# A change to a kernel

A Trainium2 kernel in Tile. Each change is traced through the code before it is run; then its result is given, and at the end why.

## The inputs

The reference program's inputs, by name, type and shape:

~~~text
x: float32 [6250, 128]
src: int32 [100000]
dst: int32 [100000]
edge_type_32: int32 [100000]
node_type_16: int32 [6250]
L0_gnn_Wk: float32 [2, 16, 128, 128]
L0_gnn_Wq: float32 [2, 16, 128, 128]
L0_gnn_Wv: float32 [2, 16, 128, 128]
L0_gnn_Wa: float32 [2, 16, 128, 128]
L0_gnn_Watt: float32 [2, 8, 32, 16, 16]
L0_gnn_Wmsg: float32 [2, 8, 32, 16, 16]
L0_gnn_pri: float32 [2, 8, 32]
L0_gnn_skip: float32 [2, 16]
L0_gnn_ln_g: float32 [2, 128]
L0_gnn_ln_b: float32 [2, 128]
L0_gnn_ff_w: float32 [128, 128]
L0_gnn_ff_b: float32 [128]
~~~

## The kernel

This version passes the check below. Parts that the changes do not touch are left out, as marked.

~~~python
from contextlib import ExitStack
import concourse.bass as bass
import concourse.tile as tile
from concourse import mybir
from concourse.bass import ds
from concourse.masks import make_identity
from concourse._compat import with_exitstack
F32 = mybir.dt.float32
BF16 = mybir.dt.bfloat16
I32 = mybir.dt.int32
U32 = mybir.dt.uint32
AF = mybir.ActivationFunctionType
ALU = mybir.AluOpType
AX = mybir.AxisListType
PSUM = bass.MemoryType.PSUM
DRAM = bass.MemoryType.DRAM
P = 128
J = 17
BIG = 1.0e30
LN_EPS = 1e-5
SB = 4
NC = 4
# ... lines 23 to 32 stand in the diff
    import math
    gone = P * (1.0 - (1.0 - 1.0 / types) ** (n // P))
    low, high = [0], [0]
    for t in range(1, types):
        share = t / types
        mean = pad + n * share - gone * min(t, AHEAD)
        dev = math.sqrt(n * share * (1 - share))
        low.append(max(0, int((mean - 5.0 * dev) // P) * P))
        high.append(int(mean + 5.0 * dev) + 1)
    assert n / types + pad + 5.0 * math.sqrt(n / types) <= width
    left = n + pad - AHEAD * (gone - 5.0 * math.sqrt(P / 4.0) / 2.0)
    return low, high, -(-int(left) // P)
@with_exitstack
def kernel_body(
    ctx: ExitStack,
    tc: tile.TileContext,
    x: bass.AP,
    src: bass.AP,
    dst: bass.AP,
    etype: bass.AP,
    ntype: bass.AP,
    Wk: bass.AP,
    Wq: bass.AP,
    Wv: bass.AP,
    Wa: bass.AP,
    Watt: bass.AP,
    Wmsg: bass.AP,
    pri: bass.AP,
    skip: bass.AP,
    ln_g: bass.AP,
    ln_b: bass.AP,
    ff_w: bass.AP,
    ff_b: bass.AP,
    out: bass.AP,
):
    nc = tc.nc
    N, D = out.shape
    NP = x.shape[0]
    NT = NP // P
    EC = src.shape[1]
    NCH = EC // J
    L, TY, _, _ = Wk.shape
    _, H, RT, HS, _ = Watt.shape
    HP = H // 2
    TG = RT // 16
    TC = TY // NC
    LOW = bins_of_degrees(P * EC / N)
    CB, MB = len(OWN_SLOTS), len(MIXED_SLOTS)
    KB = list(OWN_SLOTS) * NC + list(MIXED_SLOTS)
    NB = len(KB)
# ... lines 83 to 88 stand in the diff
    NO = [sum(KB[:b]) for b in range(NB)]
    RK = (KB[TOP] - OWN) // REST
    assert KB[TOP] == OWN + RK * REST and RK * REST * H <= P and REST == 2
    PAD = P * EC + P
    STB0 = 4
    NEAR = 64
    assert D == P and H * HS == D and H == 8 and HS == 16 and EC % J == 0 and NP > N and L == 2
    assert max(KB) * H + P <= 512 and max(KB) <= P and min(KB) >= CH and NR >= NP and NB <= P and TY == NC * TC
    WIN = SB * P
    LO, HI, NS = windows_of_types(N, NP - N, TY, WIN)
    assert NS <= NT
    WC = max(HI[t] - LO[t] for t in range(TY)) + WIN
    WB = -(-WC // P)
    assert AHEAD <= SB and AHEAD <= TY and WC >= SB * P
    keep = ctx.enter_context(tc.tile_pool(name="keep", bufs=1))
    wts = ctx.enter_context(tc.tile_pool(name="wts", bufs=1))
    dram = ctx.enter_context(tc.tile_pool(name="dram", bufs=1, space=DRAM))
    tabs = [dram.tile([(NR if l else NP) * RT, 2 * D], F32, name=f"tab{l}") for l in range(L)]
    kvs = dram.tile([PAD, 1], I32, name="kvs")
    typed = dram.tile([NB, P], BF16, name="typed")
    hqx = dram.tile([NR, 3 * D], F32, name="hqx")
    hqd, xrd = hqx[:, :2 * D], hqx[:, 2 * D:]
    qrd = dram.tile([NR, D], F32, name="qrd")
    ident = keep.tile([P, P], F32, name="ident")
    make_identity(nc, ident)
    ell = keep.tile([P, KS], I32, name="ell")
    neg = keep.tile([P, sum(KB)], BF16, name="neg")
    rows_of = keep.tile([P, P], F32, name="rows_of")
    node_of = keep.tile([P, P], F32, name="node_of")
    nth = keep.tile([P, RK], F32, name="nth")
    degr = keep.tile([P, NB], F32, name="degr")
    nonempty = keep.tile([P, NB], F32, name="nonempty")
    start = keep.tile([P, NB], I32, name="start")
    node = keep.tile([P, NB], I32, name="node")
    row2 = keep.tile([P, TG, NB], I32, name="row2")
    alpha = keep.tile([P, L, NB], F32, name="alpha")
    beta = keep.tile([P, L, NB], F32, name="beta")
    over = keep.tile([1, 1], I32, name="over")
    deepest = keep.tile([1, 1], I32, name="deepest")
    tyr = keep.tile([NB, P], BF16, name="tyr")
    all_rows = keep.tile([NB, P], BF16, name="all_rows")
# ... lines 130 to 142 left out
    def load_typed(to, w, queue=nc.scalar):
        return queue.dma_start(to, w.rearrange("t d o -> d t o"))
    by_type = bd.rearrange("p a t c -> p (a t c)")
    assert 2 * RT <= P and H * HS * HS == 2 * RT * 2 * HS
# ... lines 147 to 159 left out
    def spread_edge_weights(by_e):
        nc.vector.tensor_scalar(prit, prit, 1.0 / float(HS) ** 0.5, None, op0=ALU.mult)
# ... lines 162 to 187 left out
    def superblocks_of_slots(many):
# ... lines 189 to 196 left out
        def sums(cut):
            at = [sum(cut[:j]) for j in range(len(cut))]
            return [(i0, k) for i0, k in zip(at, cut)]
# ... lines 200 to 232 left out
    def masked(pool, types, ntb, hT, n):
        for t in types:
            xm = pool.tile([P, SB * P], F32, name="xm", bufs=TC)
            on.vector.scalar_tensor_tensor(xm[:, :n], ntb[:, :n], float(t), hT[:, :n],
# ... lines 237 to 272 left out
    def table_block(pool, ps_pool, kT, vT, i, share, bufs, store, take=None, spare=None):
# ... lines 274 to 296 left out
    pp = prep.enter_context(tc.tile_pool(name="prep", bufs=1))
# ... lines 298 to 320 left out
    rowf = pp.tile([P, 1], F32, name="rowf")
    nc.gpsimd.iota(colf, pattern=[[1, P]], base=0, channel_multiplier=0,
                   allow_small_or_imprecise_dtypes=True)
    nc.gpsimd.iota(rowf, pattern=[[0, 1]], base=0, channel_multiplier=1,
# ... lines 325 to 338 left out
    for t in range(TY):
        nc.gpsimd.memset(base_t[:, 0, t:t + 1], float(LO[t] + 1))
        nc.gpsimd.memset(base_t[:, 1, t:t + 1], float(HI[t] - LO[t]))
# ... lines 342 to 344 left out
    for j in range(BINS):
        if j == 0 or rooms[j] != rooms[j - 1]:
            nc.gpsimd.memset(caps[:, j:], float(rooms[j]))
# ... lines 348 to 360 left out
    nc.vector.tensor_scalar(above, colf, rowf, None, op0=ALU.is_gt)
# ... lines 362 to 379 left out
    nc.vector.tensor_reduce(firstmost, toward, axis=AX.X, op=ALU.max)
    ahead_f = pp.tile([P, AHEAD], F32, name="ahead_f")
    nc.vector.tensor_scalar(ahead_f, firstmost, -float(P), rowend, op0=ALU.mult, op1=ALU.add)
    ahead = pp.tile([P, AHEAD], I32, name="ahead")
    nc.vector.tensor_scalar(ahead, ahead_f, float(NP - 1), None, op0=ALU.min)
    xa = tp.tile([P, SB, D], F32, name="xg", bufs=2)
    for e in range(AHEAD):
        nc.gpsimd.indirect_dma_start(
            out=xa[:, e, :], out_offset=None, in_=x,
            in_offset=bass.IndirectOffsetOnAxis(ap=ahead[:, e:e + 1], axis=0))
# ... lines 390 to 395 left out
    for tg in range(TG):
        nc.vector.tensor_scalar(ahead_rows[:, tg], ahead_f, float(TG), float(tg),
# ... lines 398 to 403 left out
    nc.vector.tensor_scalar(below, colf, rowf, None, op0=ALU.is_lt)
# ... lines 405 to 417 left out
    def put0(st, rows_of_piece):
        put = nc.gpsimd.indirect_dma_start(
            out=tabs[0].rearrange("(n t) c -> n (t c)", t=16),
            out_offset=bass.IndirectOffsetOnAxis(ap=rows_of_piece, axis=0),
            in_=st.rearrange("p t c -> p (t c)"), in_offset=None,
# ... lines 423 to 477 left out
    nc.vector.tensor_reduce(place, got_t.rearrange("p (t i) -> p i t", t=TY), axis=AX.X, op=ALU.add)
# ... lines 479 to 488 left out
    assert nowhere * P >= NP
    cold = pp.tile([P, NT], BF16, name="cold")
    nc.vector.tensor_scalar(cold, colf[:, :NT], -float(nowhere), None, op0=ALU.add)
    inv_ps = pps.tile([P, 2, NS], F32, name="ps")
    cuts = [NT * c // 3 for c in range(4)]
    assert cuts[1] <= cuts[3] - cuts[2]
    for c0, i0 in enumerate(cuts[:3]):
# ... lines 496 to 505 left out
        nc.vector.tensor_scalar(col1[:, :k, 1], col1[:, :k, 1], rowf, None, op0=ALU.mult)
# ... lines 507 to 514 left out
    nc.vector.tensor_scalar(inv2, inv_ps[:, 0], float(P), float(nowhere * P),
# ... lines 516 to 519 left out
    nc.vector.tensor_scalar(inv, place2, float(NP - 1), None, op0=ALU.min)
# ... lines 521 to 525 left out
    def fetch(t):
# ... lines 527 to 529 left out
        for i in range(n):
            nc.gpsimd.indirect_dma_start(
                out=xg[:, i, :], out_offset=None, in_=x,
                in_offset=bass.IndirectOffsetOnAxis(ap=inv[:, old + i:old + i + 1], axis=0))
# ... lines 534 to 539 left out
    nc.vector.tensor_reduce(nfalls[:, 0:1], falls, axis=AX.X, op=ALU.add)
    lowest = pp.tile([P, 1], F32, name="lowest")
    nc.vector.tensor_copy(lowest, dsti[:, 0:1])
    nc.vector.tensor_scalar(nfalls[:, 1:2], dsti[:, EC - 1:], lowest, None, op0=ALU.subtract)
    nc.vector.tensor_scalar(nfalls[:, 1:2], nfalls[:, 1:2], float(NEAR), None, op0=ALU.is_ge)
# ... lines 545 to 547 left out
    nc.vector.scalar_tensor_tensor(kvi, srci, float(RT), eti, op0=ALU.mult, op1=ALU.add)
# ... lines 549 to 553 left out
    for tg in range(TG):
        nc.vector.tensor_scalar(rows1[:, tg], place2, float(TG), float(tg),
# ... lines 556 to 560 left out
    nc.vector.tensor_tensor(first_t[:, 0], runs[:, :, 0], cnts[:, :, 0], op=ALU.subtract)
    nc.vector.tensor_tensor(odd_t[:, 1], runs[:, :, NT - 1], first_t[:, 0], op=ALU.subtract)
    many_left = pp.tile([P, 1], F32, name="many_left")
    nc.vector.tensor_scalar(many_left, runs[:, TY - 1, NT - 1:], float(NS * P + 1), None,
# ... lines 565 to 577 left out
    def settled():
        nc.vector.tensor_tensor(first_t[:, 0], first_t[:, 0], base_t[:, 0], op=ALU.subtract)
# ... lines 580 to 583 left out
        nc.vector.tensor_scalar(odd_t[:, 1], odd_t[:, 1], float(WIN), None, op0=ALU.is_gt)
        nc.vector.tensor_reduce(odd, odd_t.rearrange("p a t -> p (a t)"), axis=AX.X, op=ALU.max)
        nc.vector.tensor_tensor(odd, odd, many_left, op=ALU.max)
        nc.vector.tensor_copy(nti, ntf)
        for i in range(2):
            nc.vector.tensor_scalar(is_row[:, i:i + 1], rowf, float(i), -1.0, op0=ALU.is_equal,
                                    op1=ALU.mult)
    def ordered(got, deg):
# ... lines 592 to 601 left out
        nc.vector.tensor_tensor(ptr, ptr, tot, op=ALU.subtract)
# ... lines 603 to 632 left out
    def degrees(got):
        rel = pp.tile([P, EC + NEAR], F32, name="rel", tag="lo")
        nc.vector.tensor_scalar(rel[:, :EC], dsti, lowest, None, op0=ALU.subtract)
        nc.vector.tensor_scalar(rel[:, EC:], colf[:, :NEAR], -1.0, float(NEAR - 1),
# ... lines 637 to 644 left out
        at = sums[:, 3 * NEAR:5 * NEAR].rearrange("p (a c) -> p a c", a=2)
        nc.vector.tensor_copy(at, parts)
# ... lines 647 to 653 left out
        nc.vector.memset(ends[:, 0:1], float(EC))
        nc.vector.tensor_tensor_scan(ends[:, 1:], near, near, float(EC), op0=ALU.min, op1=ALU.min)
        whole = pp.tile([P, NEAR], I32, name="whole")
        nc.vector.tensor_tensor(whole, ends[:, :NEAR], ends[:, 1:], op=ALU.subtract)
        part = pp.tile([P, 2, NEAR], I32, name="part")
        nc.vector.tensor_single_scalar(part[:, 0], whole, P - 1, op=ALU.bitwise_and)
        nc.vector.tensor_tensor(part[:, 1], whole, part[:, 0], op=ALU.subtract)
# ... lines 661 to 663 left out
        def counts(c0):
            sl = slice(c0, c0 + SB)
            ol = pp2.tile([P, SB, P], BF16, name="ol", tag="oc")
            nc.vector.tensor_tensor(
                ol, at[:, 0, sl].unsqueeze(2).to_broadcast([P, SB, P]),
                colf.unsqueeze(1).to_broadcast([P, SB, P]), op=ALU.is_equal)
            oh = pp2.tile([P, SB, NT], BF16, name="oh", tag="rh", bufs=1)
            nc.vector.tensor_tensor(
                oh, at[:, 1, sl].unsqueeze(2).to_broadcast([P, SB, NT]),
# ... lines 673 to 694 left out
        nc.vector.tensor_tensor(deg_far, deg_far, deg, op=ALU.subtract)
# ... lines 696 to 700 left out
    with tc.If(unsorted > 0):
# ... lines 702 to 708 left out
        with tc.For_i(0, EC, 1) as j:
# ... lines 710 to 715 left out
            nc.gpsimd.indirect_dma_start(
                out=c0, out_offset=None, in_=cnt[:],
                in_offset=bass.IndirectOffsetOnAxis(ap=pair[:, 0:1], axis=0))
# ... lines 719 to 725 left out
            nc.vector.tensor_reduce(n_same, same, axis=AX.X, op=ALU.add)
            n_prior = pp.tile([P, 1], F32, name="n_prior")
            nc.vector.tensor_reduce(n_prior, prior, axis=AX.X, op=ALU.add)
# ... lines 729 to 737 left out
            nc.vector.tensor_scalar(spare, rowf, float(NP), None, op0=ALU.add)
            nc.vector.tensor_tensor(df, df, spare, op=ALU.subtract)
            nc.vector.tensor_tensor(df, df, last, op=ALU.mult)
            to = pp.tile([P, 1], I32, name="to")
            nc.vector.tensor_tensor(to, df, spare, op=ALU.add)
            nc.gpsimd.indirect_dma_start(
                out=cnt[:], out_offset=bass.IndirectOffsetOnAxis(ap=to[:, 0:1], axis=0),
                in_=c1, in_offset=None)
            nc.gpsimd.indirect_dma_start(
                out=order[:], out_offset=bass.IndirectOffsetOnAxis(ap=pos[:, 0:1], axis=0),
                in_=pair, in_offset=None)
# ... lines 749 to 754 left out
    for r in range(N * RT, NR * RT, P):
        n = min(P, NR * RT - r)
        nc.sync.dma_start(tabs[1][r:r + n, :], zeros[:n])
    with tc.manual_schedule(engines={mybir.EngineType.Pool, *engines}):
        def rank_order():
# ... lines 760 to 763 left out
            nc.vector.tensor_scalar(real, nodef, float(N), None, op0=ALU.is_lt)
# ... lines 765 to 769 left out
            nc.vector.tensor_scalar(key, deg, float(LOW), 0.0, op0=ALU.subtract, op1=ALU.max)
            nc.vector.tensor_scalar(key, key, float(BINS - 1), float(BINS - 1),
                                    op0=ALU.min, op1=ALU.subtract)
            nc.vector.scalar_tensor_tensor(key, clsi, float(BINS), key,
                                           op0=ALU.mult, op1=ALU.subtract)
            none = pp.tile([P, NT], F32, name="none")
            nc.vector.tensor_scalar(none, real, -1.0, -float(NR + P), op0=ALU.add, op1=ALU.mult)
# ... lines 777 to 796 left out
            def classes(of):
                return of.rearrange("p (c j) -> p c j", c=NC)
            nc.vector.tensor_copy(many, row_ps)
            for c in range(NC):
# ... lines 801 to 804 left out
            nc.vector.tensor_tensor(classes(placed)[:, :, 1:], classes(upto)[:, :, 1:],
                                    classes(upto)[:, :, :BINS - 1], op=ALU.subtract)
            nc.vector.scalar_tensor_tensor(limits, cls, float(CB * P), upto,
# ... lines 808 to 813 left out
            nc.vector.tensor_tensor(parti[:, 1], placedi, parti[:, 0], op=ALU.subtract)
# ... lines 815 to 819 left out
            past = pp.tile([P, BINS, NC], F32, name="pastkeys")
            nc.vector.tensor_tensor(past.rearrange("p j c -> p c j"), classes(many),
                                    classes(placed), op=ALU.subtract)
# ... lines 823 to 825 left out
            nc.vector.tensor_scalar(full, upto[:, P - 1:P], float(MB * P), None, op0=ALU.is_gt)
# ... lines 827 to 829 left out
            nc.vector.tensor_tensor(pastf, upto, pastf, op=ALU.subtract)
            shifts = placed
            nc.vector.scalar_tensor_tensor(classes(shifts), past.rearrange("p j c -> p c j"),
                                           float(MIXED0), classes(limits),
                                           op0=ALU.add, op1=ALU.subtract)
# ... lines 835 to 837 left out
            room = pp.tile([P, NT], F32, name="past")
            seen = None
            for i0, k in superblocks(NT):
# ... lines 841 to 852 left out
                nc.vector.tensor_reduce(here, oc[:, :k].rearrange("p k c -> p c k"), axis=AX.X,
# ... lines 854 to 859 left out
                for got, what in ((move, shifts), (room, limits)):
# ... lines 861 to 863 left out
                    nc.vector.tensor_reduce(got[:, i0:i0 + k], to[:, :k], axis=AX.X, op=ALU.add)
# ... lines 865 to 867 left out
                nc.vector.tensor_reduce(rank[:, i0:i0 + k], to[:, :k], axis=AX.X, op=ALU.add)
                yield
            nc.vector.scalar_tensor_tensor(move, rank, 0.0, move, op0=ALU.is_ge, op1=ALU.mult)
            nc.vector.tensor_tensor(rank, rank, room, op=ALU.add)
            nc.vector.tensor_tensor(rank, rank, move, op=ALU.add)
            nc.vector.tensor_tensor(rank, rank, nodef, op=ALU.subtract)
# ... lines 874 to 929 left out
            nc.vector.tensor_tensor_scan(upto, ones[:, :NB], gaps[:, 1], float(N + 1),
                                         op0=ALU.mult, op1=ALU.add)
            nc.vector.tensor_tensor(upto, upto, gaps[:, 1], op=ALU.subtract)
# ... lines 933 to 936 left out
            for tg in range(TG):
                nc.vector.tensor_scalar(row2[:, tg], meta[:, 0], float(TG), float(tg - TG),
                                        op0=ALU.mult, op1=ALU.add)
            some = pp.tile([P, NB], I32, name="some")
            nc.vector.tensor_scalar(some, meta[:, 0], -1.0, float(NP - 1),
# ... lines 942 to 951 left out
            for i0, k in superblocks(NB):
                for b in range(i0, i0 + k):
                    nc.gpsimd.indirect_dma_start(
                        out=ell[:, KO[b]:KO[b] + (OWN if b == TOP else KB[b])], out_offset=None,
                        in_=kvs[:],
                        in_offset=bass.IndirectOffsetOnAxis(ap=start[:, b:b + 1], axis=0))
                    nc.vector.tensor_scalar(neg[:, NO[b]:NO[b] + KB[b]], colf[:, :KB[b]],
                                            degr[:, b:b + 1], -BIG, op0=ALU.is_ge, op1=ALU.mult)
# ... lines 960 to 965 left out
                for i in range(k):
                    nc.gpsimd.indirect_dma_start(
                        out=xr[:, i, :], out_offset=None, in_=x,
                        in_offset=bass.IndirectOffsetOnAxis(ap=some[:, i0 + i:i0 + i + 1], axis=0))
# ... lines 970 to 973 left out
                if i0 <= TOP < i0 + k:
                    for _ in beside:
                        pass
                    nc.gpsimd.indirect_dma_start(
                        out=ell[:, KO[TOP] + OWN:KO[TOP] + OWN + REST], out_offset=None, in_=kvs[:],
                        in_offset=bass.IndirectOffsetOnAxis(ap=rest_at[0][:, 0:1], axis=0))
            nc.sync.dma_start(*stored.pop())
            yield "done"
        def limits_of(meta, full, rest_at):
            past = pp.tile([P, 2], F32, name="past_own")
            nc.vector.tensor_scalar(past[:, 0:1], degr[:, TOP:TOP + 1], float(OWN), 0.0,
                                    op0=ALU.subtract, op1=ALU.max)
            many = pp.tile([P, 1], I32, name="many_rows")
            nc.vector.tensor_scalar(many, past[:, 0:1], float(REST - 1), None, op0=ALU.add)
# ... lines 988 to 997 left out
            crowd = pp.tile([P, 1], F32, name="crowd")
            nc.vector.tensor_scalar(crowd, row_ps[:, 1:2], float(P), None, op0=ALU.is_gt)
            nc.vector.tensor_scalar(rows_of, colf, ends[:, 0:1], None, op0=ALU.is_ge)
            nc.vector.scalar_tensor_tensor(rows_of, colf, ends[:, 1:2], rows_of,
                                           op0=ALU.is_lt, op1=ALU.mult)
            say = pp.tile([P, 2], F32, name="say_rows")
            nc.vector.tensor_scalar(say[:, 0:1], ends[:, 0:1], -float(REST), float(OWN),
                                    op0=ALU.mult, op1=ALU.add)
            nc.vector.tensor_tensor(say[:, 0:1], say[:, 0:1], meta[:, 1, TOP:TOP + 1], op=ALU.add)
            nc.vector.tensor_copy(say[:, 1:2], ends[:, 0:1])
            yield
            of_ps = pps.tile([P, P + 2], F32, name="ps")
            nc.tensor.matmul(of_ps[:, P:], rows_of, say, start=True, stop=True)
            nc.tensor.transpose(of_ps[:, :P], rows_of, ident)
            yield
            nc.vector.tensor_copy(node_of, of_ps[:, :P])
            got = pp.tile([P, 2], F32, name="got_rows")
            nc.vector.tensor_copy(got, of_ps[:, P:])
            at = pp.tile([P, 1], I32, name="rest_at")
            nc.vector.scalar_tensor_tensor(at, rowf, float(REST), got[:, 0:1],
                                           op0=ALU.mult, op1=ALU.add)
            rest_at.append(at)
            nc.vector.tensor_tensor(got[:, 1:2], rowf, got[:, 1:2], op=ALU.subtract)
            nc.vector.tensor_scalar(nth, colf[:, :RK], got[:, 1:2], None, op0=ALU.is_equal)
            yield
            onehot = pp.tile([P, NB, TY], F32, name="onehot")
            nc.vector.tensor_tensor(onehot, meta[:, 3].unsqueeze(2).to_broadcast([P, NB, TY]),
                                    colf[:, :TY].unsqueeze(1).to_broadcast([P, NB, TY]),
                                    op=ALU.is_equal)
            for l in range(L):
                sk = sks[l]
                oa = pp.tile([P, NB, TY], F32, name="oa", tag="srci")
                nc.vector.tensor_tensor(oa, onehot, sk.unsqueeze(1).to_broadcast([P, NB, TY]),
                                        op=ALU.mult)
                nc.vector.tensor_reduce(alpha[:, l], oa, axis=AX.X, op=ALU.add)
                nc.vector.tensor_scalar(beta[:, l], alpha[:, l], -1.0, 1.0,
                                        op0=ALU.mult, op1=ALU.add)
                nc.vector.tensor_scalar(alpha[:, l], alpha[:, l], 0.5, None, op0=ALU.mult)
                yield
            room = pp.tile([P, NB], F32, name="room")
            for b in range(NB):
# ... lines 1039 to 1044 stand in the diff
            nc.vector.tensor_tensor(two[:, 0:1], two[:, 0:1], full, op=ALU.max)
            nc.vector.tensor_tensor(two[:, 0:1], two[:, 0:1], crowd, op=ALU.max)
            nc.vector.tensor_reduce(two[:, 1:2], degr, axis=AX.X, op=ALU.max)
            two_ps = pps.tile([2, P], F32, name="ps")
            nc.tensor.transpose(two_ps, two, ident)
            yield
            most = pp.tile([2, 1], F32, name="most")
            nc.vector.tensor_reduce(most, two_ps, axis=AX.X, op=ALU.max)
            mt_ps = pps.tile([1, 2], F32, name="ps")
            nc.tensor.transpose(mt_ps, most, ident[0:2, 0:2])
            yield
            nc.vector.tensor_tensor(over, mt_ps[:, 0:1], odd[0:1, :], op=ALU.max)
            nc.vector.tensor_scalar(deepest, mt_ps[:, 1:2], 1.0, None, op0=ALU.max)
            yield
        ranking = rank_order()
        held = {}
        def first0(got):
            n = spans(0)[1]
            assert HI[0] == 0 and HI[1] <= WIN == n * P
            xg = fetched.pop(0)
            hT, kT, vT = (tp.tile([P, w], F32, name=name)
                          for name, w in (("hT", WB * P), ("kT", WC), ("vT", WC)))
            held.update(enumerate((hT, kT, vT)))
            got.append((kT, vT))
            for i0, k in ((0, 1), (1, n - 1)):
                sl = slice(i0 * P, (i0 + k) * P)
                tr = tnb.tile([P, SB * P], F32, name="tb")
                for i in range(k):
                    put = nc.tensor.transpose(tr[:, i * P:(i + 1) * P], xg[:, i0 + i, :], ident)
                    if i0 + i == 0:
                        behind(put, sorted_first[-1])
                nc.scalar.copy(hT[:, sl], tr[:, :k * P])
                if i0:
                    yield
                for i, yT in enumerate((kT, vT)):
                    ps = tnb.tile([P, SB * P], F32, name="tb")
                    nc.tensor.matmul(ps[:, :k * P], wkqv[:, i, 0, :], hT[:, sl], start=True, stop=True)
                    if i and i0:
                        nc.vector.tensor_copy(yT[:, sl], ps[:, :k * P])
                    else:
                        nc.scalar.copy(yT[:, sl], ps[:, :k * P])
                yield
            settled()
        def linears0(got, t):
# ... lines 1089 to 1092 left out
            at = nc.values_load(shift_t[0:1, t:t + 1], engines=engines, min_val=0,
# ... lines 1094 to 1117 left out
            for i, yT in enumerate((kT, vT)):
                ps = tnb.tile([P, SB * P], F32, name="tb")
                nc.tensor.matmul(ps, wkqv[:, i, t, :], hT[:, ds(at, WIN)], start=True, stop=True)
                yield
                if i:
                    nc.vector.tensor_copy(yT[:, ds(at, WIN)], ps)
                else:
                    nc.scalar.copy(yT[:, ds(at, WIN)], ps)
                yield
            held.clear()
            held.update(enumerate((hT, kT, vT)))
            got.append((kT, vT))
        load_later()
        got, stage = [], ""
        fetch(1)
        first = first0(got)
        for n, _ in enumerate(ahead_work):
            stage = next(ranking, "done")
            if n >= 5:
                next(first, None)
        for _ in first:
            pass
        nc.sync.dma_start(wq0, Wq[0].rearrange("t d o -> d t o"))
        nc.sync.dma_start(wa, Wa[0].rearrange("t d o -> d t o"))
        for t in range(TY):
            b0, _, b1 = spans(t)
            beside = linears0(got, t + 1) if t + 1 < TY else iter(())
            if t + 2 < TY:
                fetch(t + 2)
            for b in range(b0, b1):
                def store(tg, st, b=b):
                    put0(st, rows1[:, tg, b:b + 1])
                share = (1, 3) if stage in ("gathers", "done") else ()
                for half, _ in enumerate(table_block(tp, tnb, *got[t], b - b0, share, STB0, store)):
                    next(beside, None)
                    stage = next(ranking, "done")
            for _ in beside:
                pass
        for _ in ranking:
            pass
    prep.close()
    def arm(fast):
        puts = []
        stream.clear()
        if fast:
            on.hold()
        outs_put, results = [], []
        STB = 3 if fast else 2
        ep = ctx2.enter_context(tc.tile_pool(name="ep", bufs=2))
        npl = ctx2.enter_context(tc.tile_pool(name="npl", bufs=1))
        eps = npl.tile([P, 1], F32, name="eps")
        nc.vector.memset(eps, LN_EPS)
        nps = ctx2.enter_context(tc.tile_pool(name="nps", bufs=2 if fast else 5, space=PSUM))
        turn = [0]
        if fast:
            assert max(OWN, *KB[:TOP], *KB[TOP + 1:]) * H <= 2 * D
        tps = ctx2.enter_context(tc.tile_pool(name="tps", bufs=4 if fast else 3, space=PSUM))
        hold, standing = ctx2.enter_context(ExitStack()), {}
        def stand(**tiles):
            hold.close()
            standing.clear()
            if tiles:
                pool = hold.enter_context(tc.tile_pool(name="hold", bufs=1, space=PSUM))
                standing.update((name, pool.tile(shape, F32, name=name))
                                for name, shape in tiles.items())
        sbs = []
        if fast:
            mixed = [(NC * CB + i0, k, range(TY)) for i0, k in superblocks(MB)]
            evenly = sorted(superblocks_of_slots(OWN_SLOTS),
                            key=lambda at: sum(OWN_SLOTS[at[0]:at[0] + at[1]]))
            for c in range(NC):
                cut = [evenly[-1], *evenly[:-1]]
                if c == NC - 1:
                    cut = [(i0 + SB, k) for i0, k in
                           reversed(superblocks_of_slots(OWN_SLOTS[SB:]))]
                    cut += [(i0, 2) for i0 in range(SB - 2, 1, -2)] + [(1, 1), (0, 1)]
                sbs += [(c * CB + i0, k, range(c * TC, (c + 1) * TC)) for i0, k in cut]
                sbs += mixed[c:c + 1]
            assert len(mixed) < NC
        else:
            sbs = [(i0, k, range(TY)) for i0, k in superblocks(NB)]
        def types_of(i0, k):
            ntb = npl.tile([P, SB * P], BF16, name="ntb", bufs=4)
            nc.sync.dma_start(
                ntb[:, :k * P],
                typed.rearrange("b p -> (b p)")[i0 * P:(i0 + k) * P].unsqueeze(0)
                .to_broadcast([P, k * P]))
            return ntb
        def types_made(i0, k):
            by = npl.tile([NB, SB, P], BF16, name="by")
            on.vector.tensor_tensor(by[:, :k], tyr.unsqueeze(1).to_broadcast([NB, k, P]),
                                    ident[:NB, i0:i0 + k].unsqueeze(2).to_broadcast([NB, k, P]),
                                    op=ALU.mult)
# ... lines 1211 to 1218 left out
        def old_rows(of, i0, k):
            hr = npl.tile([P, SB, D], F32, name="hr", bufs=3 if fast else 1)
# ... lines 1221 to 1229 left out
        def queries0(got, i0, k, types):
            hr = old_rows(xrd, i0, k)
            if fast:
# ... lines 1233 to 1240 left out
            q = ep.tile([P, SB, D], F32, name="q")
            yield from q_rows(ps, k, q[:, :k])
            got.append((q, ntb, (hr, None)))
        def queries1(got, i0, k, types):
            hq = ep.tile([P, SB, 3, D], F32, name="hq", tag="st", bufs=STB)
# ... lines 1246 to 1249 left out
        def edges(l):
# ... lines 1251 to 1283 left out
            def query(s, i):
                at = (2 + turn[0] % 2) * D
                turn[0] += 1
                nc.scalar.copy(standing["wq"][:, at:at + D], got[s][0][:, i, :])
                return standing["wq"][:, at:at + D]
# ... lines 1289 to 1293 left out
            def finished(s, i, chunks, kvt, a, sums, den, part=None):
                i0, k, _ = sbs[s]
                b = i0 + i
                K = KB[b]
                j0, j1 = (0, K) if part is None else part
                carried = int(j0 > 0)
                av = a[:, j0:j1, :]
                rest = None
                if i0 + i == TOP:
# ... lines 1303 to 1306 left out
                on.vector.tensor_tensor(
                    av, av, neg[:, NO[b] + j0:NO[b] + j1].unsqueeze(2)
                    .to_broadcast([P, j1 - j0, H]), op=ALU.add)
                yield
                av = a[:, j0:j1 + carried, :]
                if j1 < K:
                    m = a[:, K, :]
                else:
                    m = ep.tile([P, H], F32, name="m")
                on.vector.tensor_reduce(m, av.rearrange("p k h -> p h k"), axis=AX.X, op=ALU.max)
                yield
                on.vector.tensor_tensor(
                    av, av, m.unsqueeze(1).to_broadcast([P, j1 + carried - j0, H]),
                    op=ALU.subtract)
# ... lines 1321 to 1324 left out
                on.scalar.activation(w[:, j0:j1 + carried], av, AF.Exp)
# ... lines 1326 to 1330 left out
                to = ep.tile([P, H], F32, name="den_of") if carried else den[:, i, :]
                on.vector.tensor_reduce(to, w[:, j0:j1].rearrange("p k h -> p h k"),
                                        axis=AX.X, op=ALU.add)
# ... lines 1334 to 1336 left out
                acc = standing["acc"].rearrange("p (k c) -> p k c", k=CH)
                wide = acc.shape[1]
                for j in range(len(chunks) + 1):
                    if j < len(chunks):
                        j0, j1 = chunks[j]
                        v = kvt[j][:, :j1 - j0, D:]
                        parts = [(v, v, j0)] if j else [
                            (acc, v[:, :wide], j0), (v[:, wide:], v[:, wide:], j0 + wide)]
                        for to, of, at in parts:
# ... lines 1346 to 1348 left out
                            on.vector.tensor_tensor(
                                to.rearrange("p k (h d) -> p k h d", h=H),
                                of.rearrange("p k (h d) -> p k h d", h=H),
                                w[:, at:at + c, :].unsqueeze(3).to_broadcast([P, c, H, HS]),
                                op=ALU.mult)
                    if j:
                        j0, j1 = chunks[j - 1]
                        for c0 in range(0 if j > 1 else wide, j1 - j0, wide):
                            c = min(wide, j1 - j0 - c0)
# ... lines 1358 to 1362 left out
                            sums[:, i, :].rearrange("p (h d) -> p h d", h=H),
                            w[:, K, :].unsqueeze(2).to_broadcast([P, H, HS]), op=ALU.mult)
                        on.vector.tensor_tensor(acc[:, 0], acc[:, 0], sums[:, i, :], op=ALU.add)
                    yield
                if rest is not None:
                    wk = rest[:, 3, :RK * REST * H].rearrange("p (r c) -> p r c", r=RK)
                    on.vector.tensor_tensor(
                        wk, wk, nth.unsqueeze(2).to_broadcast([P, RK, REST * H]), op=ALU.mult)
                    wr = rest[:, 3, D:D + REST * H]
                    on.vector.tensor_reduce(wr, wk.rearrange("p r c -> p c r"), axis=AX.X,
                                            op=ALU.add)
                    yield
                    v = rest[:, :REST, D:].rearrange("p k (h d) -> p k h d", h=H)
                    on.vector.tensor_tensor(
                        v, v, wr.rearrange("p (k h) -> p k h", h=H).unsqueeze(3)
                        .to_broadcast([P, REST, H, HS]), op=ALU.mult)
                    on.vector.tensor_tensor(rest[:, 2, D:], rest[:, 0, D:], rest[:, 1, D:],
                                            op=ALU.add)
                    moved(node_of, rest[:, 2, D:], rest[:, 2, :D])
                    yield
                on.vector.tensor_reduce(sums[:, i, :], acc.rearrange("p k c -> p c k"),
                                        axis=AX.X, op=ALU.add)
                if rest is not None:
                    on.vector.tensor_tensor(sums[:, i, :], sums[:, i, :], rest[:, 2, :D],
                                            op=ALU.add)
                if i == k - 1 and (part is None or carried):
                    spread(work, nodes(l, *sbs[s], sums, den, *got[s][1:], lambda gen: table(s, gen)),
                           (42 if l else 33) + (0 if len(sbs[s][2]) == TC else 13 if l else 41),
                           room(s))
            def asking(s):
                if l == 0 and mixed(s + 1):
                    return 26
                return 0.5 * GB[sbs[s][0]]
            def room(s):
                then = min(s + 1, len(sbs) - 1)
                if l or mixed(s):
                    return slots(then) - 0.5 * GB[sbs[then][0]]
                if s + 2 >= len(sbs):
                    return 0.5 * (slots(then) - 0.5 * GB[sbs[then][0]])
                return slots(then) - max(18, asking(then)) + 8
# ... lines 1403 to 1408 stand in the diff
                if gen is None:
                    if s - 2 in tables:
                        rush(pieces, tables[s - 2])
                else:
                    tables[s] = gen
                    spread(pieces, gen, 4, PIECE - 1 if s + 4 >= len(sbs) else pace(s))
            before = iter(())
            q = query(0, 0)
            for s, (i0, k, types) in enumerate(sbs):
                asked = None
                if s + 1 < len(sbs):
                    asked = queries(got, *sbs[s + 1])
                    spread(work, asked, 24 if mixed(s + 1) else 11 if l == 0 else 8, asking(s))
                sums = ep.tile([P, SB, D], F32, name="sums")
                den = ep.tile([P, SB, H], F32, name="den")
                for i in range(k):
                    b = i0 + i
                    K = KB[b]
                    a = ep.tile([P, max(KB), H], F32, name="a")
                    own = OWN if b == TOP else K
                    chunks = [(j, min(j + CH, own)) for j in range(0, own, CH)]
                    if b == TOP:
                        chunks.append((OWN, OWN + REST))
                    kvt = []
                    then = []
                    def steps():
                        for _ in range(2 if s + 2 >= len(sbs) else 1):
                            step()
                    def step(end=False):
                        if next(before, then) is then and not then:
                            if i + 1 < k:
                                then.append(query(s, i + 1))
                            elif asked and (end or work == [] or all(w[0] is not asked
                                                                     for w in work)):
                                rush(work, asked)
                                then.append(query(s + 1, 0))
                    cut = 0
                    if b == sbs[-1][0] + sbs[-1][1] - 1:
                        cut = (K - 2 * CH) // CH
                        assert cut > 0 and (K + 1) * H <= 2 * D and K < max(KB)
                    for j0, j1 in chunks:
# ... lines 1450 to 1462 stand in the diff
                                    after(get, put, "rows of the table")
                                puts.clear()
                            elif at == KO[sbs[0][0]]:
                                for load in load_next(nc.sync):
                                    after(load, get, "the first table goes first")
                        kk = kv[:, :c, :D]
                        rest = b == TOP and j0 == OWN
                        if rest:
                            moved(rows_of, got[s][0][:, i, :], kv[:, 2, :D])
                        of = kv[:, 2, :D] if rest else q
                        stream[nc.vector] = nc.vector.tensor_tensor(
                            kk, kk, of.unsqueeze(1).to_broadcast([P, c, D]), op=ALU.mult)
                        steps()
                        tick(c / 3)
                        to = (kv[:, 3, D:D + c * H].rearrange("p (k h) -> p k h", h=H) if rest
                              else a[:, j0:j1, :])
                        nc.vector.tensor_reduce(to, kk.rearrange("p k (h d) -> p k h d", h=H),
                                                axis=AX.X, op=ALU.add)
                        if rest:
                            nc.vector.tensor_tensor(
                                kv[:, 3, :RK * c * H].rearrange("p (r c) -> p r c", r=RK),
                                nth.unsqueeze(2).to_broadcast([P, RK, c * H]),
                                kv[:, 3, D:D + c * H].unsqueeze(1).to_broadcast([P, RK, c * H]),
                                op=ALU.mult)
                        if cut and len(kvt) == cut:
                            for _ in before:
                                pass
                            before = finished(s, i, chunks[:cut], kvt[:cut], a, sums, den,
                                              (0, j1))
                        steps()
                        tick(c / 3)
                        steps()
                        tick(c / 3)
                        leave()
                    for _ in before:
                        pass
                    if not then:
                        step(end=True)
                    before = finished(s, i, chunks[cut:], kvt[cut:], a, sums, den,
                                      (chunks[cut][0], K) if cut else None)
                    q = then[0] if then else None
# ... lines 1504 to 1521 left out
        def normalized(acc, den, i0, k):
            rd = ep.tile([P, SB, H], F32, name="rd")
# ... lines 1524 to 1529 left out
            hag = ep.tile([P, SB, D], F32, name="hag", bufs=1)
# ... lines 1531 to 1578 left out
        def nodes(l, i0, k, types, sums, den, ntb, hr, table):
# ... lines 1580 to 1582 left out
            final = fast and i0 == sbs[-1][0]
# ... lines 1584 to 1612 left out
            for i in range(k):
                on.vector.scalar_tensor_tensor(hs[:, i, :], hs[:, i, :], mv[:, i, 0:1], gt[:, l],
                                               op0=ALU.subtract, op1=ALU.mult)
# ... lines 1616 to 1625 left out
            if not last:
                if fast and i0 == sbs[0][0]:
                    spread_edge_weights(turned(
                        [tps.tile([P, SB * P], F32, name="tb") for _ in range(2)]))
                if fast and len(types) > TC:
# ... lines 1631 to 1649 left out
                elif fast:
# ... lines 1651 to 1694 left out
            for i in range(k):
                on.vector.tensor_scalar(o[:, i, :], f[:, i * P:(i + 1) * P], mv[:, i, 0:1],
                                        rs[:, i:i + 1], op0=ALU.subtract, op1=ALU.mult)
                if fast and not final:
# ... lines 1699 to 1707 left out
        def scatter(tg, st, b):
            put = nc.gpsimd.indirect_dma_start(
                out=tabs[1].rearrange("(n t) c -> n (t c)", t=16),
                out_offset=bass.IndirectOffsetOnAxis(ap=row2[:, tg, b:b + 1], axis=0),
                in_=st.rearrange("p t c -> p (t c)"), in_offset=None,
# ... lines 1713 to 1715 left out
            if fast:
# ... lines 1717 to 1719 left out
        def spare(n):
            return standing.get(f"spare{n % 2}")
        def pieces_of(i0, k, kT, vT, final=False):
# ... lines 1723 to 1727 left out
            for i in range(k):
                def store(tg, st, b=i0 + i):
                    late.append([8, (tg, st, b)])
                yield from steps(table_block(ep, tps, kT, vT, i, (1, 3) if final else (), STB,
                                             store, spare=spare))
            while late and not fast:
                later()
        def put_out(o, i0, i):
            b = i0 + i
            put = nc.gpsimd.indirect_dma_start(
                out=out, out_offset=bass.IndirectOffsetOnAxis(ap=node[:, b:b + 1], axis=0),
                in_=o[:, i, :], in_offset=None, bounds_check=N - 1, oob_is_err=False)
            if fast:
# ... lines 1741 to 1743 left out
        def edges_any(l):
            with tc.tile_pool(name="sp", bufs=1) as sp:
# ... lines 1746 to 1764 left out
                with tc.For_i(0, rounds, 1):
                    for b in range(NB):
                        ki = sp.tile([P, 1], I32, name="ki", bufs=2)
                        nc.gpsimd.indirect_dma_start(
                            out=ki, out_offset=None, in_=kvs[:],
                            in_offset=bass.IndirectOffsetOnAxis(ap=pos[:, b:b + 1], axis=0))
                        kv = sp.tile([P, 2 * D], F32, name="skv", bufs=2)
                        nc.gpsimd.indirect_dma_start(
                            out=kv, out_offset=None, in_=tabs[l][:],
                            in_offset=bass.IndirectOffsetOnAxis(ap=ki[:, 0:1], axis=0))
# ... lines 1775 to 1777 left out
                        nc.vector.tensor_tensor(kv[:, :D], kv[:, :D], qa[:, b, :], op=ALU.mult)
                        e = sp.tile([P, 2, H], F32, name="se", bufs=2)
                        a = sp.tile([P, H], F32, name="sa", bufs=2)
                        nc.vector.tensor_reduce(a, kv[:, :D].rearrange("p (h d) -> p h d", h=H),
                                                axis=AX.X, op=ALU.add)
# ... lines 1783 to 1785 left out
                        nc.vector.tensor_tensor(e[:, 0], m[:, b, :], mn, op=ALU.subtract)
                        nc.vector.tensor_tensor(e[:, 1], a, mn, op=ALU.subtract)
# ... lines 1788 to 1791 left out
                        for what, w in ((acc[:, b, :], e[:, 0]), (kv[:, D:], e[:, 1])):
# ... lines 1793 to 1795 left out
                        nc.vector.tensor_tensor(acc[:, b, :], acc[:, b, :], kv[:, D:], op=ALU.add)
                    nc.vector.tensor_scalar(left, left, -1.0, None, op0=ALU.add)
                    nc.vector.tensor_scalar(pos, pos, 1.0, float(PAD - 1),
# ... lines 1799 to 1810 left out
        if not fast:
            for i0, k in superblocks(NT):
# ... lines 1813 to 1824 left out
                for i in range(k):
                    def store(tg, st, b=i0 + i):
                        nc.sync.dma_start(
                            tabs[0].rearrange("(n g t) c -> g n (t c)", g=TG, t=16)[
                                tg, b * P:(b + 1) * P, :],
                            st.rearrange("p t c -> p (t c)"))
                    for _ in table_block(ep, tps, outs[0], outs[1], i, (), STB, store):
                        pass
        for l in range(L):
            if l == 0:
                if not fast:
# ... lines 1836 to 1840 left out
            if fast:
# ... lines 1842 to 1859 left out
def kernel(**inputs):
# ... lines 1861 to 1878 left out
    for name, a in given.items():
# ... lines 1880 to 1887 left out
~~~

## The check

Each version is built for the chip and then run in the instruction-level simulator with its race detector on. The run must end, and the outputs must be finite and agree with the reference within bounds. A version can fail by a data race, a semaphore race, a deadlock, NaN or inf, wrong values, a read of memory that it has not written, or a refusal by the build. The simulator fills memory that was never written with NaN and refuses most reads of bytes that still belong to an earlier tile. Tile gives a tile its slot at its first write; tiles of one tag take their slots in the order in which the code first writes them, while other ready work may be reordered; a deadlock over slots is found when the kernel is built.

## Change 1, to the kernel above

~~~diff
--- before.py
+++ after.py
@@ -23,10 +23,13 @@
 BINS = P // NC
 CH = 4
 PIECE = 6
+RING = 12
 def bins_of_degrees(lam):
     return max(0, int(lam - 3.0 * lam ** 0.5))
 OWN_SLOTS = (25, 21, 19, 18, 17, 16, 15, 15, 14, 12, 11)
 MIXED_SLOTS = (42, 20, 16, 14, 9)
+FEW = {(0, 22): 112, (0, 23): 80, (0, 24): 48, (1, 20): 112, (7, 14): 96, (8, 13): 112, (10, 10): 112}
+FEW_MIXED = {(1, 17): 112, (1, 18): 112, (1, 19): 112, (2, 13): 96, (2, 14): 96, (2, 15): 96}
 OWN, REST = 26, 2
 AHEAD = 4
 def windows_of_types(n, pad, types, width):
@@ -83,6 +86,11 @@
     MIXED0 = NC * CB * P
     NR = NB * P
     TOP = NC * CB
+    few = {(c * CB + b, j): n for c in range(NC) for (b, j), n in FEW.items()}
+    few.update(((NC * CB + b, j), n) for (b, j), n in FEW_MIXED.items())
+    assert all(n % 16 == 0 and j < KB[b] and (b, j - 1) not in few or few[b, j - 1] >= n
+               for (b, j), n in few.items())
+    assert all(j == KB[b] - 1 or (b, j + 1) in few for b, j in few)
     GB = [OWN + REST if b == TOP else KB[b] for b in range(NB)]
     KO = [sum(GB[:b]) for b in range(NB)]
     KS = sum(GB)
@@ -1039,6 +1047,15 @@
                 nc.vector.memset(room[:, b:b + 1], float(KB[b]))
                 if b % 4 == 3:
                     yield
+            beyond = pp.tile([P, 1], F32, name="beyond")
+            for (b, j), n in few.items():
+                if b < CB or b >= TOP:
+                    nc.vector.tensor_scalar(beyond, rowf, float(n), None, op0=ALU.is_ge)
+                    nc.vector.tensor_tensor(room[:, b:b + 1], room[:, b:b + 1], beyond,
+                                            op=ALU.subtract)
+            for c in range(1, NC):
+                nc.vector.tensor_copy(room[:, c * CB:(c + 1) * CB], room[:, :CB])
+            yield
             two = pp.tile([P, 2], F32, name="two")
             nc.vector.tensor_tensor(room, degr, room, op=ALU.is_gt)
             nc.vector.tensor_reduce(two[:, 0:1], room, axis=AX.X, op=ALU.max)
@@ -1403,6 +1420,7 @@
             def mixed(s):
                 return l == 0 and s < len(sbs) and len(sbs[s][2]) > TC
             tables = {}
+            fed, filled = [0], set()
             def pace(s):
                 return max(PIECE, 0.9 * slots(s + 2) / (TG * sbs[s][1]))
             def table(s, gen):
@@ -1450,13 +1468,19 @@
                         c = j1 - j0
                         if b == sbs[-1][0] + sbs[-1][1] - 1 and j1 > K - 2 * CH:
                             closing.append(b)
-                        kv = ep.tile([P, CH, 2 * D], F32, name="kv", bufs=12)
+                        kv = ep.tile([P, CH, 2 * D], F32, name="kv", bufs=RING)
                         kvt.append(kv)
+                        chunk = fed[0] % RING
+                        fed[0] += 1
                         for j in range(j0, j1):
                             at = KO[b] + j
+                            n = few.get((b, j), P)
+                            if (chunk, j - j0) not in filled:
+                                filled.add((chunk, j - j0))
+                                n = P
                             get = nc.gpsimd.indirect_dma_start(
-                                out=kv[:, j - j0, :], out_offset=None, in_=tabs[l][:],
-                                in_offset=bass.IndirectOffsetOnAxis(ap=ell[:, at:at + 1], axis=0))
+                                out=kv[:n, j - j0, :], out_offset=None, in_=tabs[l][:],
+                                in_offset=bass.IndirectOffsetOnAxis(ap=ell[:n, at:at + 1], axis=0))
                             gathered[0] = True
                             if l == 1:
                                 for put in puts:
~~~

### Trace

1. The diff, hunk by hunk.
 - Constants: `RING = 12`, and tables `FEW` and `FEW_MIXED` mapping (block, slot) to a partition count.
 - In `kernel_body`: the dictionary `few` over absolute block numbers, with two asserts.
 - In `limits_of`: a new [P, 1] F32 tile `beyond` in `pp`, subtractions from `room`, copies of `room` columns, one more `yield`.
 - In `edges(l)`: Python state `fed` and `filled`.
 - In the chunk loop: `bufs=RING` for the tag `kv`, and the gather writes `kv[:n, j - j0, :]` with index `ell[:n, at:at + 1]`.

2. Asserts. `OWN_SLOTS` has 11 entries, so `CB` is 11, `TOP` is 44 and `NB` is 49. First trip (0, 22): 112 % 16 is 0, 22 < 25, and (0, 21) is absent, so it holds. Then (0, 23) needs 112 >= 80 and (0, 24) needs 80 >= 48. The last slots are 24 of 25, 20 of 21, 14 of 15, 13 of 14 and 10 of 11. Mixed block 1 ends at 19 of 20, block 2 at 15 of 16. Every count is a multiple of 16. Both asserts hold, and the build does not stop here.

3. `limits_of`. Could `room` be wrong or unwritten? The loop `nc.vector.memset(room[:, b:b + 1], float(KB[b]))` writes all 49 columns first. `beyond` is written by the `is_ge` on `rowf`, an existing tile, before each subtract. For block 0, rows 0-47 keep 25, rows 48-79 get 24, rows 80-111 get 23, rows 112-127 get 22. That equals the number of slots still gathered in those rows.
 Columns 11-43 then come from columns 0-10, whose own-block capacities are the same; columns 44-48 are handled by `b >= TOP`. The operands are SBUF F32 on VectorE, all starting at partition 0. Tile orders the rewrites of `beyond`, so no race arises.

4. Does the limit reach the choice of arm? `nc.vector.tensor_tensor(room, degr, room, op=ALU.is_gt)` feeds `two[:, 0:1]` and then `over`. A node with more edges than its shortened room therefore raises `over`. The use of `over` for the arm is in left-out lines. The extra `yield` moves the generator by one step, but `for _ in beside: pass` drains it.

5. Values. In rows `n..127` a skipped slot `j` satisfies `degr <= j` when `over` is clear. `neg` there is -1e30 from `is_ge` times `-BIG`. With finite old content the score becomes about -1e30, and a row with an edge gets weight 0 after the exponential. The scheme therefore expects arithmetic on old bytes to be harmless, provided they are finite.

6. The gather itself. `out=kv[:n, j - j0, :]` is [n, 256] F32 and `ell[:n, at:at + 1]` holds n indices, so the shapes agree. With n = 112 it writes partitions 0-111 only. No printed line writes partitions 112-127 of that new tile: there is no memset and no copy before the reader.

7. The reader. `kk = kv[:, :c, :D]` keeps all 128 partitions, and `nc.vector.tensor_tensor(kk, kk, of..., op=ALU.mult)` reads it whole. Later `finished` reads `v = kvt[j][:, :j1 - j0, D:]`, also over 128 partitions. Neither was shortened to n. The question is what those bytes are when n < 128.

8. Guard `filled`. It makes the first use of each (chunk % 12, offset) full. Hand run, taking the large superblock `evenly[-1]` of class 0 as blocks 0-3 (the body of `superblocks_of_slots` is left out). Block 0, K = 25: seven chunks, numbers 0-6, the last being (24, 25). All are first uses, so n = 128. Block 1, K = 21: chunks 7-12. Chunk 11 covers slots 16-19 and is also a first use. Number 12 gives `12 % 12 = 0`, and (0, 0) was added by block 0's first chunk.
 So for (1, 20) n stays 112. This `kv` is the thirteenth tile of a tag with 12 slots, so it must take a slot that an earlier tile had; a round-robin choice gives block 0's first chunk.

9. Does that guard close the read? It closes the NaN question for never-written memory: some earlier tile filled the physical bytes. It does not make partitions 112-127, offset 0, part of the new tile's writes. Those bytes, 256 F32 in each of 16 partitions, were last written through the older `kv` tile, by its gather and the in-place multiply. The check refuses most reads of bytes that still belong to an earlier tile, and the multiply of step 7 is such a read. The slot being the same physical place does not change the owner, since each `ep.tile(...)` call makes a new tile.

10. Does this depend on the unseen superblock order? Whatever the order, `filled` has at most 12 × 4 entries, and each block of class 1 repeats `FEW`. Block (1 × 11 + 0), slots 22-24, comes after far more than 12 chunks, so by then every chunk slot and offset these need, including offset 0, is in `filled`. A shortened gather into a recycled tile is certain in the fast arm. Layer 1 calls `edges` again with `filled` fresh; that restores full first writes for 12 chunks and nothing more.

11. The remaining places. The `b == TOP` rest chunk uses slots 26 and 27 of block 44; `few` names no entry for block 44, so n is 128 there. The `kv` size and buffer count are unchanged at 12, so no slot is added or lost and no new deadlock arises. Semaphores come from Tile, and the shortened DMA keeps its completion and its position on the queue; a race between the gather and the multiply is not opened, since the same tile orders them. Space grows by one [P, 1] tile in `pp`.

12. Weighing. The asserts, the limits and the weights hold. The fault met first is the full-partition read of `kv` after a gather of 112 partitions into a recycled slot. It follows on every schedule of the fast arm, before any output value could matter. The forecast is a refused read of an earlier tile's bytes; what remains open is only whether the ownership check sees a slot of the same tag as foreign.

Verdict before the run: it reads memory that it has not written, or goes out of bounds (chance of passing: 14 in 100).

### Result

The version read memory that it had not written, or went out of bounds.

~~~text
RuntimeError: Attempt to read data for sbuf tensor kv_6826 (id: 591) accessed memory that's potentially conflicting with
  - kv_6524 (line 1471, id: 552)
~~~

## Trying a fix

Step 9 found it: the message reads kv_6826 and finds bytes of kv_6524, made by the tile call of line 1471. The guard `filled` remembers a ring position across tiles; a repair can make each position one lasting tile, so that the old rows are its own.

~~~diff
--- before.py
+++ after.py
@@ -1422,4 +1422,6 @@
             tables = {}
             fed, filled = [0], set()
+            ring = [ep.tile([P, CH, 2 * D], F32, name=f"kv{r}", tag=f"kv{r}", bufs=1)
+                    for r in range(RING)]
             def pace(s):
                 return max(PIECE, 0.9 * slots(s + 2) / (TG * sbs[s][1]))
@@ -1469,8 +1471,8 @@
                         if b == sbs[-1][0] + sbs[-1][1] - 1 and j1 > K - 2 * CH:
                             closing.append(b)
-                        kv = ep.tile([P, CH, 2 * D], F32, name="kv", bufs=RING)
-                        kvt.append(kv)
                         chunk = fed[0] % RING
                         fed[0] += 1
+                        kv = ring[chunk]
+                        kvt.append(kv)
                         for j in range(j0, j1):
                             at = KO[b] + j
~~~

Twelve tiles of one buffer take the space of twelve buffers, and the first gather at each position and offset is full, so later whole reads meet finite bytes of their own tile. The new risk is trace order: a reader in `finished` written after the gather that reuses its tile would see new rows. Three steps per chunk seem to leave room, but left-out yields and the `on` wrapper remain open. Chance of passing: 72 in 100.

The patched version passed the check.

The run confirms that one lasting tile per ring position ends the refused read. The patched version was not run on a chip. The patch cures the fault: `ring[chunk]` fixes the bytes that `filled` counts on, and the short gathers stay. It gives up the wait of a new tile for readers written later in the code. The first assert on `few` also deserves mending: its `or` skips `n % 16 == 0` for chained entries.

## Why change 1 failed

The rule comes from the check's statement: most reads of bytes that still belong to an earlier tile are refused, and ownership goes by tile, not by address or tag. Before the change these lines were protected because every gather wrote all 128 partitions of each slot that the multiply then read.

Chip (not run): the stale rows are finite table data, in part already multiplied in place, and `neg` gives them weight 0 where the node has an edge. That requires the pool's slots to follow `chunk`, which the printed lines do not fix before the repair.

The trace in hindsight. The forecast was right, by the right cause; steps 6, 7 and 9 decided it. One clause of step 10 is false: a fresh `filled` does not restore full first writes "for 12 chunks and nothing more", since a short chunk, such as number 6 in step 8's order, fills only its offset 0 and leaves offsets 1 to 3 for a later round; the forecast does not turn on it. Step 9's claim that the guard closes the NaN question is sure only if the pool's slots follow `chunk`, which the patched version makes certain. Step 8 rested on the left-out body of `superblocks_of_slots` and on a guessed round-robin slot; the message does not show that the read tile is that thirteenth one. The result settles step 12's doubt: a tile of the same tag counts as foreign.

To carry over. When a change shortens a write into a rotating pool tile, compare the partitions written with those every later instruction reads: a first full write through an earlier tile of that tag does not cover the new tile.
